# A change to a kernel

A Trainium2 kernel in Tile for eight cores. Each change is traced through the code before it is run; then its result is given, and at the end why.

## The inputs

From the reference program:

~~~python
kernel_name = 'mk_adaln_d1_jaxref_r8_4f4051'
~~~

The reference program's inputs, by name, type and shape, before any split over the cores:

~~~text
L0_attn_x: bfloat16 [4, 256, 256]
L0_attn_Wq: bfloat16 [256, 256]
L0_attn_bq: bfloat16 [256]
L0_attn_Wk: bfloat16 [256, 256]
L0_attn_bk: bfloat16 [256]
L0_attn_Wv: bfloat16 [256, 256]
L0_attn_bv: bfloat16 [256]
L0_attn_Wo: bfloat16 [256, 256]
L0_attn_bo: bfloat16 [256]
L0_ffn_w_router: bfloat16 [8, 256]
L0_ffn_wg: bfloat16 [8, 640, 256]
L0_ffn_wu: bfloat16 [8, 640, 256]
L0_ffn_wd: bfloat16 [8, 256, 640]
L0_ffn_sg: bfloat16 [2, 640, 256]
L0_ffn_su: bfloat16 [2, 640, 256]
L0_ffn_sd: bfloat16 [2, 256, 640]
L0_c: bfloat16 [4, 256]
L0_wmod: bfloat16 [256, 1536]
~~~

## The kernel

This version passes the check below.

~~~python
import math
from concourse import mybir, masks
import concourse.bass as bass
BF = mybir.dt.bfloat16
FH = mybir.dt.float16
F32 = mybir.dt.float32
AF = mybir.ActivationFunctionType
OP = mybir.AluOpType
AX = mybir.AxisListType
GROUPS = [list(range(8))]
ALL = ("core_a", "core_b", "hbm")
BIG = 1.0e9
WARM = 28
def input_shard_spec():
    return {
        "L0_attn_x": (("core_a", "core_b"), None, None),
        "L0_c": (("core_a", "core_b"), None),
        "L0_ffn_wg": (ALL, None, None),
        "L0_ffn_wu": (ALL, None, None),
        "L0_ffn_wd": (ALL, None, None),
        "L0_ffn_sg": ("core_a", ("core_b", "hbm"), None),
        "L0_ffn_su": ("core_a", ("core_b", "hbm"), None),
        "L0_ffn_sd": (None, ALL, None),
    }
class InOrder:
    pinned = True
    def __init__(self, tc, engine):
        self.tc, self.engine = tc, engine
    def __getattr__(self, name):
        call = getattr(self.engine, name)
        def ordered(*args, **kw):
            ins = call(*args, **kw)
            return self.tc.keep_in_program_order(ins) if InOrder.pinned else ins
        return ordered
def kernel(tc, ins, outs):
    nc = tc.nc
    pe, act, dve = (InOrder(tc, e) for e in (nc.tensor, nc.scalar, nc.vector))
    out = outs[0]
    x_d = ins["L0_attn_x"]
    with (
        tc.sbuf_pool(name="sb", bufs=1) as sb,
        tc.sbuf_pool(name="rot", bufs=2) as rot,
        tc.sbuf_pool(name="act3", bufs=4) as act3,
        tc.psum_pool(name="pS", bufs=3) as pS,
        tc.psum_pool(name="pX", bufs=1) as pX,
        tc.psum_pool(name="pP", bufs=2) as pP,
        tc.psum_pool(name="pM", bufs=1) as pM,
        tc.psum_pool(name="pW", bufs=1) as pW,
    ):
        def S(shape, dt=BF, name=None):
            return sb.tile(shape, dt, name=name)
        xt = S([128, 2, 256], name="xt")
        cT = S([128, 2], name="cT")
        wmod = S([128, 2, 1536], name="wmod")
        wm_d = ins["L0_wmod"].rearrange("(k p) n -> p k n", p=128)
        wn = {k: S([128, 2, 256], name="n" + k) for k in ("Wk", "Wq", "Wv", "Wo")}
        bcb = S([128, 2, 2], name="bcb")
        brow = {k: S([1, 256], name="r" + k) for k in ("bv", "bo")}
        sgn = S([80, 2, 256], name="sgn")
        sun = S([80, 2, 256], name="sun")
        sdn = S([64, 640], name="sdn")
        wgn = S([128, 5, 256], name="wgn")
        wun = S([128, 5, 256], name="wun")
        wdn = S([128, 2, 640], name="wdn")
        wrn = S([8, 256], name="wrn")
        def load_w(k):
            nc.sync.dma_start(out=wn[k][:], in_=ins["L0_attn_" + k].rearrange("(o p) c -> p o c", p=128))
        nc.scalar.dma_start(out=cT[:], in_=ins["L0_c"][0].rearrange("(k p) -> p k", p=128))
        nc.sync.dma_start(out=xt[:], in_=x_d[0].rearrange("(b p) f -> p b f", p=128))
        load_w("Wk")
        load_w("Wq")
        nc.sync.dma_start(out=wmod[:, :, 0:512], in_=wm_d[:, :, 0:512])
        load_w("Wv")
        for i, k in enumerate(("bk", "bq")):
            nc.sync.dma_start(out=bcb[:, i, :], in_=ins["L0_attn_" + k].rearrange("(g p) -> p g", p=128))
        nc.sync.dma_start(out=sgn[:], in_=ins["L0_ffn_sg"][0].rearrange("(n p) c -> p n c", p=80))
        nc.sync.dma_start(out=sun[:], in_=ins["L0_ffn_su"][0].rearrange("(n p) c -> p n c", p=80))
        nc.sync.dma_start(out=sdn[:], in_=ins["L0_ffn_sd"].rearrange("j h i -> (j h) i"))
        nc.sync.dma_start(out=brow["bv"][:], in_=ins["L0_attn_bv"].rearrange("(o h) -> o h", o=1))
        nc.sync.dma_start(out=wgn[:], in_=ins["L0_ffn_wg"][0].rearrange("(m p) c -> p m c", p=128))
        nc.sync.dma_start(out=wun[:], in_=ins["L0_ffn_wu"][0].rearrange("(m p) c -> p m c", p=128))
        nc.sync.dma_start(out=wdn[:], in_=ins["L0_ffn_wd"][0].rearrange("(o p) i -> p o i", p=128))
        nc.sync.dma_start(out=wmod[:, :, 512:1536], in_=wm_d[:, :, 512:1536])
        load_w("Wo")
        nc.sync.dma_start(out=brow["bo"][:], in_=ins["L0_attn_bo"].rearrange("(o h) -> o h", o=1))
        nc.sync.dma_start(out=wrn[:], in_=ins["L0_ffn_w_router"][:, :])
        zeros = S([128, 512], name="zeros")
        ones = S([1, 128], name="ones")
        nhalf = S([128, 2], F32, name="nhalf")
        warm = S([1, 1], F32, name="warm")
        dve.memset(ones[:], 1.0)
        dve.memset(zeros[:], 0.0)
        dve.memset(nhalf[:], -0.5)
        ebase = S([128, 8], F32, name="ebase")
        dve.memset(ebase[:], math.e)
        act.activation(warm[:], ones[:, 0:1], AF.Exp)
        identf = S([128, 128], F32, name="identf")
        ident = S([128, 128], name="ident")
        identh = S([128, 128], FH, name="identh")
        masks.make_identity(nc, identf[:])
        par_v = nc.vector.partition_id() % 2
        par_g = nc.gpsimd.partition_id() % 2
        srcS = S([128, 4, 128], name="srcS")
        maskS = S([128, 2, 128], name="maskS")
        nc.gpsimd.memset(srcS[:, 1, :], BIG)
        for i, sg_ in ((0, -1), (2, 1), (3, -1)):
            nc.gpsimd.affine_select(out=srcS[:, i, :], in_=zeros[:, 0:128], compare_op=OP.is_ge, fill=BIG, base=0,
                                    pattern=[[sg_, 128]], channel_multiplier=-sg_)
        def pm_tile():
            return pM.tile([128, 512], F32, name="pm")
        def pw_tile(dt=F32):
            return pW.tile([128, 512 if dt == F32 else 1024], dt, name="pw")
        count = {"ps": 0}
        def ps_tile(dt=F32):
            count["ps"] += 1
            pool = pX if count["ps"] % 4 == 0 else pS
            return pool.tile([128, 512 if dt == F32 else 1024], dt, name="ps")
        def pp_tile(dt=F32):
            return pP.tile([128, 512], dt, name="pp")
        def tps(dst_ps, src, np_in):
            pe.transpose(dst_ps, src, ident[0:np_in, 0:np_in])
        po = pm_tile()
        def fill(n, cols=128):
            for i in range(n):
                pe.matmul(po[:, 384:384 + cols], lhsT=zeros[:, 0:128], rhs=zeros[:, 0:cols], start=True, stop=True)
        fill(WARM)
        par_pe = nc.tensor.partition_id() % 2
        sc1 = S([128, 2], F32, name="sc1")
        scf = S([128, 2], F32, name="scf")
        scT = S([128, 2, 2], name="scT")
        modT = S([128, 8], F32, name="modT")
        st = S([128, 2, 6], F32, name="st")
        mv = S([128, 2, 2], F32, name="mv")
        rs = S([128, 2], F32, name="rs")
        xn = S([128, 2, 256], F32, name="xn")
        dve.tensor_scalar(sc1[:], cT[:], -1.0, 87.0, op0=OP.mult, op1=OP.min)
        act.activation(sc1[:], sc1[:], AF.Exp)
        dve.bn_stats(st[:, 0, :], xt[:, 0, :])
        dve.bn_stats(st[:, 1, :], xt[:, 1, :])
        dve.tensor_scalar(sc1[:], sc1[:], 1.0, None, op0=OP.add)
        dve.bn_aggr(mv[:, 0, :], st[:, 0, :])
        dve.bn_aggr(mv[:, 1, :], st[:, 1, :])
        dve.reciprocal(sc1[:], sc1[:])
        dve.tensor_scalar(rs[:], mv[:, :, 1:2].rearrange("p b o -> p (b o)"), 1e-5, None, op0=OP.add)
        tc.keep_in_program_order(nc.gpsimd.tensor_tensor(rs[:], rs[:], nhalf[:], op=OP.pow))
        nc.gpsimd.tensor_copy(maskS[:], srcS[:, bass.ds(par_g * 2, 2), :])
        dve.tensor_copy(ident[:], identf[:])
        dve.tensor_tensor(scf[:], cT[:], sc1[:], op=OP.mult)
        dve.tensor_copy(identh[:], identf[:])
        dve.tensor_copy(scT[:, :, 0], scf[:])
        dve.tensor_tensor(scT[:, :, 1], scf[:], scT[:, :, 0], op=OP.subtract)
        evm = S([128, 2], F32, name="evm")
        for t in range(2):
            dve.tensor_reduce(evm[:, t:t + 1], identf[:].rearrange("p (a t d) -> p t a d", t=2, d=16)[:, t],
                              axis=AX.XY, op=OP.add)
        dve.tensor_scalar(evm[:], evm[:], -0.25, None, op0=OP.mult)
        def mod_cols(base, pm):
            for n in range(4):
                for k in range(2):
                    for s in range(2):
                        pe.matmul(pm[:, n:n + 1], lhsT=wmod[:, k, base + n * 128:base + (n + 1) * 128],
                                  rhs=scT[:, k, s:s + 1], start=(k == 0 and s == 0), stop=(k == 1 and s == 1))
        def mod_evac(half, pm):
            dve.tensor_copy(modT[:, 4 * half:4 * half + 2], pm[:, 0:2])
            dve.tensor_scalar(modT[:, 4 * half + 2:4 * half + 4], pm[:, 2:4], 1.0, None, op0=OP.add)
        wT = {}
        def attn_weight(k, copy, pw):
            wT[k] = S([128, 2, 256], name="t" + k)
            for c in range(2):
                for o in range(2):
                    tps(pw[:, c * 256 + o * 128:c * 256 + (o + 1) * 128], wn[k][:, o, c * 128:(c + 1) * 128], 128)
            copy(wT[k][:].rearrange("p c o -> p (c o)"), pw[:, 0:512])
        attn_weight("Wk", act.copy, ps_tile(BF))
        attn_weight("Wq", act.copy, ps_tile(BF))
        mod_cols(0, po[:, 272:276])
        ph = [pp_tile() for c in range(2)]
        for b in range(2):
            dve.tensor_scalar(xn[:, b, :], xt[:, b, :], mv[:, b, 0:1], rs[:, b:b + 1], op0=OP.subtract, op1=OP.mult)
        mod_evac(0, po[:, 272:276])
        for b in range(2):
            for c in range(2):
                pe.transpose(ph[c][:, b * 128:(b + 1) * 128], xn[:, b, c * 128:(c + 1) * 128], identf[:])
        hf = S([128, 2, 256], F32, name="hf")
        hT = S([128, 2, 2, 256], name="hT")
        def hi_part(c):
            act.activation(hT[:, 0, c, :], ph[c][:, 0:256], AF.Identity, bias=modT[:, c:c + 1], scale=modT[:, 2 + c:3 + c])
        def f32_part(c):
            dve.tensor_scalar(hf[:, c, :], ph[c][:, 0:256], modT[:, 2 + c:3 + c], modT[:, c:c + 1], op0=OP.mult, op1=OP.add)
        bcol = S([128, 2, 2], F32, name="bcol")
        dve.tensor_copy(bcol[:], bcb[:])
        hi_part(0)
        f32_part(1)
        hi_part(1)
        f32_part(0)
        attn_weight("Wv", act.copy, ps_tile(BF))
        for c in (1, 0):
            dve.tensor_tensor(hT[:, 1, c, :], hf[:, c, :], hT[:, 0, c, :], op=OP.subtract)
        sgT = S([128, 2, 8, 160], name="sgT")
        suT = S([128, 2, 8, 160], name="suT")
        sdT = S([128, 10, 8, 32], name="sdT")
        sgm = S([128, 2, 160], name="sgm")
        sum_ = S([128, 2, 160], name="sum_")
        sdm = S([128, 10, 32], name="sdm")
        def shared_weights():
            pw = pw_tile(BF)
            for i, src in enumerate((sgn, sun)):
                for c in range(2):
                    for n in range(2):
                        o = i * 320 + c * 160 + n * 80
                        tps(pw[:, o:o + 80], src[:, n, c * 128:(c + 1) * 128], 80)
            for m in range(5):
                tps(pw[:, 640 + m * 64:640 + (m + 1) * 64], sdn[:, m * 128:(m + 1) * 128], 64)
            return pw
        def shared_gather(pw):
            act.copy(sgm[:].rearrange("p c i -> p (c i)"), pw[:, 0:320])
            act.copy(sum_[:].rearrange("p c i -> p (c i)"), pw[:, 320:640])
            act.copy(sdm[:].rearrange("p (j m) h -> p m j h", j=2),
                     pw[:, 640:960].rearrange("p (m j h) -> p m j h", m=5, j=2))
            with tc.collective(replica_groups=GROUPS, shared_outs=[sgT[:], suT[:], sdT[:]], sems=1, stream="w") as cc:
                inc = 0
                for dst, src in ((sgT, sgm), (suT, sum_), (sdT, sdm)):
                    inc += cc.remote_dma_broadcast_einops(dst[:], src[:], remote_sem=cc.sems[0], repeat="R p c i -> S p c R i")
                cc.wait_inc(cc.sems[0], inc, acquire=[sgT[:], suT[:], sdT[:]])
        wall = [S([128, 8, 768], name=f"wall{m}") for m in range(5)]
        wmine = [S([128, 768], name=f"wmine{m}") for m in range(5)]
        def piece(m, copy, pool=pw_tile):
            pw = pool(BF)
            for i, src in enumerate((wgn, wun)):
                for c in range(2):
                    tps(pw[:, i * 256 + c * 128:i * 256 + (c + 1) * 128], src[:, m, c * 128:(c + 1) * 128], 128)
            for o in range(2):
                tps(pw[:, 512 + o * 128:512 + (o + 1) * 128], wdn[:, o, m * 128:(m + 1) * 128], 128)
            copy(wmine[m][:], pw[:, 0:768])
            with tc.collective(replica_groups=GROUPS, shared_outs=[wall[m][:]], sems=1, stream=f"e{m}") as cc:
                inc = cc.remote_dma_broadcast_einops(wall[m][:], wmine[m][:], remote_sem=cc.sems[0], repeat="R p f -> S p R f")
                cc.wait_inc(cc.sems[0], inc, acquire=[wall[m][:]])
        pw_shared = shared_weights()
        fill(6)
        KT = S([128, 2, 256], F32, name="KT")
        QT = S([128, 2, 2, 128], F32, name="QT")
        Va = S([128, 2, 16, 33], FH, name="Va")
        nc.gpsimd.memset(Va[:, :, :, 16:17], 1.0)
        HL = [(0, 0), (0, 1), (1, 1), (1, 0)]
        pk, pq = {}, {}
        pvt = pp_tile()
        pv = [pvt[:, b * 256:(b + 1) * 256] for b in range(2)]
        def k_mm(g, i):
            s, c = HL[i]
            pe.matmul(pk[g][:, 0:256], lhsT=wT["Wk"][:, c, g * 128:(g + 1) * 128],
                      rhs=hT[:, s, c, :], start=(i == 0), stop=(i == 3))
        def q_mm(g, i):
            s, c = HL[i]
            pe.matmul(pq[g][:, 0:128], lhsT=wT["Wq"][:, c, g * 128:(g + 1) * 128],
                      rhs=hT[:, s, c, bass.ds(par_pe * 128, 128)], start=(i == 0), stop=(i == 3))
        def v_mm(b, i):
            s, c = HL[i]
            pe.matmul(pv[b], lhsT=hT[:, s, c, b * 128:(b + 1) * 128], rhs=wT["Wv"][:, c, :], start=False, stop=(b == 1 and i == 3))
        def qk_evac(g):
            act.activation(KT[:, g, :], pk[g][:, 0:256], AF.Identity, bias=bcol[:, 0, g:g + 1])
            for t in range(2):
                dve.tensor_scalar(QT[:, g, t, :], pq[g][:, 0:128], bcol[:, 1, g:g + 1], evm[:, t:t + 1],
                                  op0=OP.add, op1=OP.mult)
        for g in range(2):
            pk[g] = ps_tile()
            pq[g] = ps_tile()
        for b in range(2):
            pe.matmul(pv[b], lhsT=ones[:], rhs=brow["bv"][:], start=(b == 0), stop=False)
        for g in range(2):
            for i in range(2):
                k_mm(g, i)
            for i in range(2):
                q_mm(g, i)
        for i in range(2):
            v_mm(0, i)
        for g in range(2):
            for i in range(2, 4):
                k_mm(g, i)
            for i in range(2, 4):
                q_mm(g, i)
            qk_evac(g)
        for i in range(2, 4):
            v_mm(0, i)
        for i in range(4):
            v_mm(1, i)
        gab = S([128, 2, 256], F32, name="gab")
        gtmp = S([128, 2, 256], F32, name="gtmp")
        gpos = S([128, 2, 256], F32, name="gpos")
        scB = S([128, 2, 2, 128], name="scB")
        nc.gpsimd.tensor_copy(scB[:], scT[:].unsqueeze(3).to_broadcast([128, 2, 2, 128]))
        def gates_mm():
            pg = pw_tile()
            for i, base in ((0, 512), (1, 1280)):
                for k in range(2):
                    for s in range(2):
                        pe.matmul(pg[:, i * 256:(i + 1) * 256], lhsT=scB[:, k, s, :], rhs=wmod[:, k, base:base + 256],
                                  start=(k == 0 and s == 0), stop=(k == 1 and s == 1))
            return pg
        def gates_clamp(i):
            dve.tensor_scalar(gpos[:, i, :], gtmp[:, i, :], 0.0, None, op0=OP.is_ge)
            dve.tensor_scalar(gab[:, i, :], gtmp[:, i, :], -0.25, None, op0=OP.min)
            dve.tensor_scalar(gtmp[:, i, :], gtmp[:, i, :], 0.25, None, op0=OP.max)
            dve.copy_predicated(gab[:, i, :], gpos[:, i, :].bitcast(mybir.dt.uint32), gtmp[:, i, :])
        pss = {}
        def scores(units):
            for u in units:
                pss[u] = ps_tile()
            for t in range(2):
                for u in units:
                    g, j = u // 4, u % 4
                    pe.matmul(pss[u][:, t * 256:(t + 1) * 256], lhsT=QT[32 * j:32 * j + 32, g, t, :],
                              rhs=KT[32 * j:32 * j + 32, g, :], start=True, stop=True, tile_position=(32 * j, 0))
        scores((0, 1, 2, 3))
        for b in range(2):
            act.copy(Va[:, b, :, 0:16], pv[b].rearrange("p (h d) -> p h d", d=16))
        shared_gather(pw_shared)
        nm = S([128, 8, 2], F32, name="nm")
        P = S([128, 8, 2, 256], FH, name="P")
        PT = S([128, 8, 2, 2, 128], FH, name="PT")
        nS = S([128, 4, 2, 256], F32, name="nS")
        def row_max(u):
            for t in range(2):
                dve.tensor_tensor_reduce(out=nS[:, u % 4, t, :], in0=maskS[:].rearrange("p b k -> p (b k)"),
                                         in1=pss[u][:, t * 256:(t + 1) * 256], scale=1.0, scalar=3.0e38, op0=OP.add, op1=OP.min,
                                         accum_out=nm[:, u, t:t + 1])
        def exps(u):
            for t in range(2):
                act.activation(P[:, u, t, :], nS[:, u % 4, t, :], AF.Exp, bias=nm[:, u, t:t + 1], scale=-1.0)
        pts = {}
        def p_transpose(u):
            pts[u] = pp_tile(FH)
            for t in range(2):
                for b in range(2):
                    pe.transpose(pts[u][:, t * 256 + b * 128:t * 256 + (b + 1) * 128], P[:, u, t, b * 128:(b + 1) * 128], identh[:])
        def p_copy(u, copy):
            copy(PT[:, u].rearrange("p t b q -> p (t b q)"), pts[u][:])
        def values(u):
            for t in range(2):
                h = 2 * u + t
                for b in range(2):
                    pe.matmul(po[:, h * 17:(h + 1) * 17], lhsT=PT[:, u, t, b, :], rhs=Va[:, b, h, 0:17], start=(b == 0), stop=False)
                    pe.matmul(po[:, h * 17:h * 17 + 16], lhsT=PT[:, u, t, b, :], rhs=Va[:, b, h, 17:33], start=False, stop=(b == 1))
        def v_lo(b):
            dve.tensor_tensor(Va[:, b, :, 17:33], pv[b].rearrange("p (h d) -> p h d", d=16), Va[:, b, :, 0:16], op=OP.subtract)
        v_lo(0)
        v_lo(1)
        row_max(0)
        exps(0)
        piece(0, act.copy)
        row_max(1)
        mod_cols(768, po[:, 280:284])
        mod_evac(1, po[:, 280:284])
        exps(1)
        row_max(2)
        p_transpose(0)
        scores((4, 5))
        p_copy(0, dve.tensor_copy)
        exps(2)
        row_max(3)
        p_transpose(1)
        values(0)
        p_copy(1, dve.tensor_copy)
        attn_weight("Wo", act.copy, pw_tile(BF))
        exps(3)
        p_transpose(2)
        scores((6, 7))
        row_max(4)
        exps(4)
        p_copy(2, dve.tensor_copy)
        values(1)
        p_transpose(3)
        row_max(5)
        pg = gates_mm()
        exps(5)
        p_copy(3, dve.tensor_copy)
        values(2)
        p_transpose(4)
        row_max(6)
        act.copy(gtmp[:].rearrange("p i f -> p (i f)"), pg[:])
        exps(6)
        values(3)
        p_copy(4, dve.tensor_copy)
        fill(4)
        p_transpose(5)
        row_max(7)
        exps(7)
        act.activation(warm[:], ones[:, 0:1], AF.Silu)
        values(4)
        p_copy(5, dve.tensor_copy)
        fill(4)
        p_transpose(6)
        values(5)
        p_copy(6, dve.tensor_copy)
        gates_clamp(0)
        p_transpose(7)
        values(6)
        p_copy(7, dve.tensor_copy)
        piece(1, act.copy, ps_tile)
        values(7)
        ob = S([128, 256], F32, name="ob")
        rcp = S([128, 16], F32, name="rcp")
        pov = po[:, 0:272].rearrange("p (h d) -> p h d", d=17)
        dve.reciprocal(rcp[:], pov[:, :, 16:17].rearrange("p h o -> p (h o)"))
        dve.tensor_tensor(ob[:].rearrange("p (h d) -> p h d", d=16), pov[:, :, 0:16],
                          rcp[:].unsqueeze(2).to_broadcast([128, 16, 16]), op=OP.mult)
        oT = S([128, 2, 2, 128], name="oT")
        fill(6)
        pot = [ps_tile() for c in range(2)]
        for c in range(2):
            pe.transpose(pot[c][:, 0:128], ob[:, c * 128:(c + 1) * 128], identf[:])
            act.copy(oT[:, 0, c, :], pot[c][:, 0:128])
        for c in range(2):
            dve.tensor_tensor(oT[:, 1, c, :], pot[c][:, 0:128], oT[:, 0, c, :], op=OP.subtract)
        px = pm_tile()
        pe.matmul(px[:, 0:256], lhsT=ones[:], rhs=brow["bo"][:], start=True, stop=False)
        for i, (s, c) in enumerate(((0, 0), (0, 1), (1, 0), (1, 1))):
            pe.matmul(px[:, 0:256], lhsT=oT[:, s, c, :], rhs=wT["Wo"][:, c, :], start=False, stop=(i == 3))
        piece(2, act.copy, ps_tile)
        wrT = S([128, 2, 8], F32, name="wrT")
        wrf = S([8, 256], F32, name="wrf")
        nc.gpsimd.tensor_copy(wrf[:], wrn[:])
        prw = ps_tile()
        for c in range(2):
            pe.transpose(prw[:, c * 8:(c + 1) * 8], wrf[:, c * 128:(c + 1) * 128], identf[0:8, 0:8])
        act.copy(wrT[:].rearrange("p c e -> p (c e)"), prw[:, 0:16])
        x1 = S([128, 256], F32, name="x1")
        dve.tensor_tensor(x1[:], px[:, 0:256], gab[:, 0, :], op=OP.mult)
        dve.tensor_tensor(x1[:], x1[:], xt[:, bass.ds(par_v, 1), :].rearrange("p o f -> p (o f)"), op=OP.add)
        pf = pp_tile()
        def fill2(n):
            for i in range(n):
                pe.matmul(pf[:, 0:128], lhsT=oT[:, 0, 0, :], rhs=oT[:, 0, 1, :], start=True, stop=True)
        st2 = S([128, 6], F32, name="st2")
        mv2 = S([128, 2], F32, name="mv2")
        rs2 = S([128, 1], F32, name="rs2")
        dve.bn_stats(st2[:], x1[:])
        dve.bn_aggr(mv2[:], st2[:])
        dve.tensor_scalar(rs2[:], mv2[:, 1:2], 1e-5, None, op0=OP.add)
        tc.keep_in_program_order(nc.gpsimd.tensor_tensor(rs2[:], rs2[:], nhalf[:, 0:1], op=OP.pow))
        gates_clamp(1)
        piece(3, act.copy)
        fill2(4)
        piece(4, act.copy, ps_tile)
        fill2(4)
        xn2 = S([128, 256], F32, name="xn2")
        dve.tensor_scalar(xn2[:], x1[:], mv2[:, 0:1], rs2[:], op0=OP.subtract, op1=OP.mult)
        h2b = S([128, 2, 128], name="h2b")
        h2f = S([128, 2, 128], F32, name="h2f")
        ph2 = [pp_tile() for c in range(2)]
        for c in range(2):
            pe.transpose(ph2[c][:, 0:128], xn2[:, c * 128:(c + 1) * 128], identf[:])
        act.activation(h2b[:, 0, :], ph2[0][:, 0:128], AF.Identity, bias=modT[:, 4:5], scale=modT[:, 6:7])
        dve.tensor_scalar(h2b[:, 1, :], ph2[1][:, 0:128], modT[:, 7:8], modT[:, 5:6], op0=OP.mult, op1=OP.add)
        act.activation(h2f[:, 0, :], ph2[0][:, 0:128], AF.Identity, bias=modT[:, 4:5], scale=modT[:, 6:7])
        dve.tensor_scalar(h2f[:, 1, :], ph2[1][:, 0:128], modT[:, 7:8], modT[:, 5:6], op0=OP.mult, op1=OP.add)
        sgf = sgT[:].rearrange("p c r i -> p c (r i)")
        suf = suT[:].rearrange("p c r i -> p c (r i)")
        sdf = sdT[:].rearrange("p m r h -> p m (r h)")
        prl = pw_tile()
        for c in range(2):
            pe.matmul(prl[:, 0:8], lhsT=h2f[:, c, :], rhs=wrT[:, c, :], start=(c == 0), stop=(c == 1))
        ysh = pm_tile()
        accs = {"s": ysh[:, 0:256]}
        opened, left = set(), {}
        def bank_of(e):
            return "s" if e == "s" else (e // 2 if e < 6 else e)
        def chunk(e, m):
            if e == "s":
                return ([sgf[:, c, m * 128:(m + 1) * 128] for c in range(2)], [suf[:, c, m * 128:(m + 1) * 128] for c in range(2)], sdf[:, m, :])
            return ([wall[m][:, e, c * 128:(c + 1) * 128] for c in range(2)],
                    [wall[m][:, e, 256 + c * 128:256 + (c + 1) * 128] for c in range(2)], wall[m][:, e, 512:768])
        seq = [("s", m) for m in range(10)] + [(e, m) for m in range(2) for e in range(8)] + [(e, m) for e in range(8) for m in range(2, 5)]
        groups = [seq[i:i + 2] for i in range(0, len(seq), 2)]
        for e, m in seq:
            left[bank_of(e)] = left.get(bank_of(e), 0) + 1
        pgu, acts = {}, {}
        def gate_up(k):
            pgu[k] = pS.tile([128, 512], F32, name="ps")
            for i, (e, m) in enumerate(groups[k]):
                for c in range(2):
                    pe.matmul(pgu[k][:, i * 128:(i + 1) * 128], lhsT=chunk(e, m)[0][c], rhs=h2b[:, c, :], start=(c == 0), stop=(c == 1))
            for i, (e, m) in enumerate(groups[k]):
                for c in range(2):
                    pe.matmul(pgu[k][:, 256 + i * 128:256 + (i + 1) * 128], lhsT=chunk(e, m)[1][c], rhs=h2b[:, c, :], start=(c == 0), stop=(c == 1))
        def glu(k):
            gs = rot.tile([128, 256], BF, name="gs")
            acts[k] = act3.tile([128, 256], BF, name="act")
            act.activation(gs[:], pgu[k][:, 0:256], AF.Silu)
            dve.tensor_tensor(acts[k][:], gs[:], pgu[k][:, 256:512], op=OP.mult)
        def down(k):
            done = []
            for i, (e, m) in enumerate(groups[k]):
                if e not in accs:
                    if e == 0:
                        t = pX.tile([128, 512], F32, name="ps")
                        accs[0], accs[1] = t[:, 0:256], t[:, 256:512]
                    elif e < 6:
                        t = pp_tile()
                        accs[e], accs[e + 1] = t[:, 0:256], t[:, 256:512]
                    else:
                        accs[e] = (pm_tile() if e == 6 else pw_tile())[:, 0:256]
                b = bank_of(e)
                left[b] -= 1
                pe.matmul(accs[e], lhsT=acts[k][:, i * 128:(i + 1) * 128], rhs=chunk(e, m)[2], start=(b not in opened), stop=(left[b] == 0))
                opened.add(b)
                if left[b] == 0:
                    done.append(b)
            return done
        sc = S([128, 8], F32, name="sc")
        top = S([128, 8], F32, name="top")
        rep = S([128, 8], F32, name="rep")
        dn = S([128, 1], F32, name="dn")
        comb = S([128, 8], F32, name="comb")
        t2 = S([128, 256], F32, name="t2")
        rgb = S([128, 256], F32, name="rgb")
        acc = S([128, 256], F32, name="acc")
        ofin = S([128, 256], name="ofin")
        def router1():
            dve.tensor_scalar(sc[:], prl[:, 0:8], -1.0, 87.0, op0=OP.mult, op1=OP.min)
            tc.keep_in_program_order(nc.gpsimd.tensor_tensor(sc[:], ebase[:], sc[:], op=OP.pow))
        def router2():
            dve.tensor_scalar(sc[:], sc[:], 1.0, None, op0=OP.add)
            dve.reciprocal(sc[:], sc[:])
            dve.max(top[:], sc[:])
        def router3():
            dve.tensor_tensor(dn[:], top[:, 0:1], top[:, 1:2], op=OP.add)
            dve.memset(top[:, 2:8], -5.0)
            dve.reciprocal(dn[:], dn[:])
        def router4():
            dve.match_replace(rep[:], top[:], sc[:], -1.0)
            dve.tensor_scalar(rep[:], rep[:], 0.0, None, op0=OP.is_lt)
            dve.scalar_tensor_tensor(comb[:], sc[:], dn[:], rep[:], op0=OP.mult, op1=OP.mult)
        def combine(b):
            if b == "s":
                dve.tensor_tensor(acc[:], accs["s"], rgb[:], op=OP.add)
                return
            for e in ((2 * b, 2 * b + 1) if b < 3 else (b,)):
                queue.append(e)
        def combine_one():
            e = queue.pop(0)
            dve.scalar_tensor_tensor(acc[:], accs[e], comb[:, e:e + 1], acc[:], op0=OP.mult, op1=OP.add)
        def recip(i):
            dve.reciprocal(rgb[:, i * 64:(i + 1) * 64], gab[:, 1, i * 64:(i + 1) * 64])
        queue = []
        side = {0: router1, 1: lambda: recip(0), 2: lambda: recip(1), 3: lambda: recip(2), 4: lambda: recip(3),
                5: lambda: dve.tensor_tensor(rgb[:], x1[:], rgb[:], op=OP.mult), 7: router2, 8: router3, 9: router4}
        for k in range(len(groups) + 2):
            if k < len(groups):
                gate_up(k)
                glu(k)
            if k in side:
                side[k]()
            if queue:
                combine_one()
            if k >= 2:
                for b in down(k - 2):
                    combine(b)
        while queue:
            combine_one()
        dve.tensor_tensor(ofin[:], acc[:], gab[:, 1, :], op=OP.mult)
        oall = S([128, 8, 256], name="oall")
        with tc.collective(replica_groups=GROUPS, shared_outs=[oall[:]], sems=1, stream="o") as cc:
            inc = cc.remote_dma_broadcast_einops(oall[:], ofin[:], remote_sem=cc.sems[0], repeat="R p f -> S p R f")
            cc.wait_inc(cc.sems[0], inc, acquire=[oall[:]])
        nc.sync.dma_start(out=out.rearrange("b s f -> (b s) f").rearrange("(r p) f -> p r f", p=128), in_=oall[:])
~~~

## The check

Each version is built for the chip and then run in the instruction-level simulator with its race detector on. The run must end, and the outputs must be finite and agree with the reference within bounds. A version can fail by a data race, a semaphore race, a deadlock, NaN or inf, wrong values, a read of memory that it has not written, or a refusal by the build. The simulator fills memory that was never written with NaN and refuses most reads of bytes that still belong to an earlier tile. Tile gives a tile its slot at its first write; tiles of one tag take their slots in the order in which the code first writes them, while other ready work may be reordered; a deadlock over slots is found when the kernel is built. The race detector takes semaphore waits and drains, with what follows from them, as order. Queue order serves between TensorE's matmuls and transposes, except in the row-tile case below; on another engine it does not order a compute instruction's write after an earlier compute instruction's read, whatever the distance. It also counts as data races, when nothing orders them, two engines on one PSUM bank and 32-partition quadrant, reads included; two matmuls from different row tiles of one tiling mode into one bank and quadrant; and two Pool instructions in which different Q7 cores both read or both write the same 16 partitions, the cores being counted from each operand's start partition. A wait on an engine's compute instruction covers its earlier compute instructions. Most reads of SBUF or PSUM bytes last written under another tensor's name are refused, padding included.

## Change 1, to the kernel above

~~~diff
--- before.py
+++ after.py
@@ -71,12 +71,9 @@
         load_w("Wq")
         nc.sync.dma_start(out=wmod[:, :, 0:512], in_=wm_d[:, :, 0:512])
         load_w("Wv")
-        for i, k in enumerate(("bk", "bq")):
-            nc.sync.dma_start(out=bcb[:, i, :], in_=ins["L0_attn_" + k].rearrange("(g p) -> p g", p=128))
         nc.sync.dma_start(out=sgn[:], in_=ins["L0_ffn_sg"][0].rearrange("(n p) c -> p n c", p=80))
         nc.sync.dma_start(out=sun[:], in_=ins["L0_ffn_su"][0].rearrange("(n p) c -> p n c", p=80))
         nc.sync.dma_start(out=sdn[:], in_=ins["L0_ffn_sd"].rearrange("j h i -> (j h) i"))
-        nc.sync.dma_start(out=brow["bv"][:], in_=ins["L0_attn_bv"].rearrange("(o h) -> o h", o=1))
         nc.sync.dma_start(out=wgn[:], in_=ins["L0_ffn_wg"][0].rearrange("(m p) c -> p m c", p=128))
         nc.sync.dma_start(out=wun[:], in_=ins["L0_ffn_wu"][0].rearrange("(m p) c -> p m c", p=128))
         nc.sync.dma_start(out=wdn[:], in_=ins["L0_ffn_wd"][0].rearrange("(o p) i -> p o i", p=128))
@@ -113,10 +110,12 @@
         count = {"ps": 0}
         def ps_tile(dt=F32):
             count["ps"] += 1
-            pool = pX if count["ps"] % 4 == 0 else pS
+            pool = pX if count["ps"] % 4 == 0 and "fill" not in count else pS
             return pool.tile([128, 512 if dt == F32 else 1024], dt, name="ps")
         def pp_tile(dt=F32):
             return pP.tile([128, 512], dt, name="pp")
+        def pp_tile_b(dt=BF):
+            return pP.tile([128, 1024], dt, name="pp")
         def tps(dst_ps, src, np_in):
             pe.transpose(dst_ps, src, ident[0:np_in, 0:np_in])
         po = pm_tile()
@@ -135,6 +134,9 @@
         xn = S([128, 2, 256], F32, name="xn")
         dve.tensor_scalar(sc1[:], cT[:], -1.0, 87.0, op0=OP.mult, op1=OP.min)
         act.activation(sc1[:], sc1[:], AF.Exp)
+        for i, k in enumerate(("bk", "bq")):
+            act.dma_start(out=bcb[:, i, :], in_=ins["L0_attn_" + k].rearrange("(g p) -> p g", p=128))
+        act.dma_start(out=brow["bv"][:], in_=ins["L0_attn_bv"].rearrange("(o h) -> o h", o=1))
         dve.bn_stats(st[:, 0, :], xt[:, 0, :])
         dve.bn_stats(st[:, 1, :], xt[:, 1, :])
         dve.tensor_scalar(sc1[:], sc1[:], 1.0, None, op0=OP.add)
@@ -178,7 +180,7 @@
             dve.tensor_scalar(xn[:, b, :], xt[:, b, :], mv[:, b, 0:1], rs[:, b:b + 1], op0=OP.subtract, op1=OP.mult)
         mod_evac(0, po[:, 272:276])
         for b in range(2):
-            for c in range(2):
+            for c in (1, 0):
                 pe.transpose(ph[c][:, b * 128:(b + 1) * 128], xn[:, b, c * 128:(c + 1) * 128], identf[:])
         hf = S([128, 2, 256], F32, name="hf")
         hT = S([128, 2, 2, 256], name="hT")
@@ -186,15 +188,17 @@
             act.activation(hT[:, 0, c, :], ph[c][:, 0:256], AF.Identity, bias=modT[:, c:c + 1], scale=modT[:, 2 + c:3 + c])
         def f32_part(c):
             dve.tensor_scalar(hf[:, c, :], ph[c][:, 0:256], modT[:, 2 + c:3 + c], modT[:, c:c + 1], op0=OP.mult, op1=OP.add)
+        def lo_part(c):
+            dve.tensor_tensor(hT[:, 1, c, :], hf[:, c, :], hT[:, 0, c, :], op=OP.subtract)
         bcol = S([128, 2, 2], F32, name="bcol")
         dve.tensor_copy(bcol[:], bcb[:])
+        hi_part(1)
+        f32_part(1)
         hi_part(0)
-        f32_part(1)
-        hi_part(1)
+        lo_part(1)
         f32_part(0)
         attn_weight("Wv", act.copy, ps_tile(BF))
-        for c in (1, 0):
-            dve.tensor_tensor(hT[:, 1, c, :], hf[:, c, :], hT[:, 0, c, :], op=OP.subtract)
+        lo_part(0)
         sgT = S([128, 2, 8, 160], name="sgT")
         suT = S([128, 2, 8, 160], name="suT")
         sdT = S([128, 10, 8, 32], name="sdT")
@@ -235,12 +239,12 @@
                 inc = cc.remote_dma_broadcast_einops(wall[m][:], wmine[m][:], remote_sem=cc.sems[0], repeat="R p f -> S p R f")
                 cc.wait_inc(cc.sems[0], inc, acquire=[wall[m][:]])
         pw_shared = shared_weights()
-        fill(6)
+        shared_gather(pw_shared)
         KT = S([128, 2, 256], F32, name="KT")
         QT = S([128, 2, 2, 128], F32, name="QT")
         Va = S([128, 2, 16, 33], FH, name="Va")
         nc.gpsimd.memset(Va[:, :, :, 16:17], 1.0)
-        HL = [(0, 0), (0, 1), (1, 1), (1, 0)]
+        HL = [(0, 1), (0, 0), (1, 1), (1, 0)]
         pk, pq = {}, {}
         pvt = pp_tile()
         pv = [pvt[:, b * 256:(b + 1) * 256] for b in range(2)]
@@ -263,42 +267,28 @@
         for g in range(2):
             pk[g] = ps_tile()
             pq[g] = ps_tile()
-        for b in range(2):
-            pe.matmul(pv[b], lhsT=ones[:], rhs=brow["bv"][:], start=(b == 0), stop=False)
         for g in range(2):
-            for i in range(2):
+            for i in range(4):
                 k_mm(g, i)
-            for i in range(2):
-                q_mm(g, i)
-        for i in range(2):
-            v_mm(0, i)
-        for g in range(2):
-            for i in range(2, 4):
-                k_mm(g, i)
-            for i in range(2, 4):
                 q_mm(g, i)
             qk_evac(g)
-        for i in range(2, 4):
-            v_mm(0, i)
-        for i in range(4):
-            v_mm(1, i)
         gab = S([128, 2, 256], F32, name="gab")
         gtmp = S([128, 2, 256], F32, name="gtmp")
         gpos = S([128, 2, 256], F32, name="gpos")
         scB = S([128, 2, 2, 128], name="scB")
         nc.gpsimd.tensor_copy(scB[:], scT[:].unsqueeze(3).to_broadcast([128, 2, 2, 128]))
-        def gates_mm():
-            pg = pw_tile()
-            for i, base in ((0, 512), (1, 1280)):
+        def gates_mm(i, base, pg):
+            if True:
                 for k in range(2):
                     for s in range(2):
                         pe.matmul(pg[:, i * 256:(i + 1) * 256], lhsT=scB[:, k, s, :], rhs=wmod[:, k, base:base + 256],
                                   start=(k == 0 and s == 0), stop=(k == 1 and s == 1))
-            return pg
-        def gates_clamp(i):
+        def clamp_a(i):
             dve.tensor_scalar(gpos[:, i, :], gtmp[:, i, :], 0.0, None, op0=OP.is_ge)
             dve.tensor_scalar(gab[:, i, :], gtmp[:, i, :], -0.25, None, op0=OP.min)
+        def clamp_b(i):
             dve.tensor_scalar(gtmp[:, i, :], gtmp[:, i, :], 0.25, None, op0=OP.max)
+        def clamp_c(i):
             dve.copy_predicated(gab[:, i, :], gpos[:, i, :].bitcast(mybir.dt.uint32), gtmp[:, i, :])
         pss = {}
         def scores(units):
@@ -311,8 +301,10 @@
                               rhs=KT[32 * j:32 * j + 32, g, :], start=True, stop=True, tile_position=(32 * j, 0))
         scores((0, 1, 2, 3))
         for b in range(2):
-            act.copy(Va[:, b, :, 0:16], pv[b].rearrange("p (h d) -> p h d", d=16))
-        shared_gather(pw_shared)
+            pe.matmul(pv[b], lhsT=ones[:], rhs=brow["bv"][:], start=(b == 0), stop=False)
+        for b in range(2):
+            for i in range(4):
+                v_mm(b, i)
         nm = S([128, 8, 2], F32, name="nm")
         P = S([128, 8, 2, 256], FH, name="P")
         PT = S([128, 8, 2, 2, 128], FH, name="PT")
@@ -341,69 +333,82 @@
                     pe.matmul(po[:, h * 17:h * 17 + 16], lhsT=PT[:, u, t, b, :], rhs=Va[:, b, h, 17:33], start=False, stop=(b == 1))
         def v_lo(b):
             dve.tensor_tensor(Va[:, b, :, 17:33], pv[b].rearrange("p (h d) -> p h d", d=16), Va[:, b, :, 0:16], op=OP.subtract)
+        def v_hi(b):
+            act.copy(Va[:, b, :, 0:16], pv[b].rearrange("p (h d) -> p h d", d=16))
+        row_max(0)
+        exps(0)
+        v_hi(0)
+        v_hi(1)
+        row_max(1)
+        exps(1)
+        p_transpose(0)
+        row_max(2)
+        exps(2)
         v_lo(0)
         v_lo(1)
-        row_max(0)
-        exps(0)
         piece(0, act.copy)
-        row_max(1)
+        scores((4, 5))
+        p_copy(0, dve.tensor_copy)
+        row_max(3)
+        exps(3)
+        p_transpose(1)
         mod_cols(768, po[:, 280:284])
         mod_evac(1, po[:, 280:284])
-        exps(1)
-        row_max(2)
-        p_transpose(0)
-        scores((4, 5))
-        p_copy(0, dve.tensor_copy)
-        exps(2)
-        row_max(3)
-        p_transpose(1)
+        p_copy(1, dve.tensor_copy)
         values(0)
-        p_copy(1, dve.tensor_copy)
-        attn_weight("Wo", act.copy, pw_tile(BF))
-        exps(3)
         p_transpose(2)
         scores((6, 7))
         row_max(4)
+        attn_weight("Wo", act.copy, pw_tile(BF))
         exps(4)
         p_copy(2, dve.tensor_copy)
         values(1)
         p_transpose(3)
         row_max(5)
-        pg = gates_mm()
         exps(5)
+        pg = pw_tile()
+        gates_mm(0, 512, pg)
         p_copy(3, dve.tensor_copy)
         values(2)
         p_transpose(4)
+        gates_mm(1, 1280, pg)
         row_max(6)
-        act.copy(gtmp[:].rearrange("p i f -> p (i f)"), pg[:])
         exps(6)
+        p_copy(4, dve.tensor_copy)
         values(3)
-        p_copy(4, dve.tensor_copy)
-        fill(4)
         p_transpose(5)
         row_max(7)
+        act.copy(gtmp[:].rearrange("p i f -> p (i f)"), pg[:])
         exps(7)
         act.activation(warm[:], ones[:, 0:1], AF.Silu)
+        pf = pX.tile([128, 512], F32, name="ps")
+        count["fill"] = 1
+        def fill2(n):
+            for i in range(n):
+                pe.matmul(pf[:, 0:128], lhsT=hT[:, 0, 0, 0:128], rhs=hT[:, 0, 1, 0:128], start=True, stop=True)
+        p_copy(5, dve.tensor_copy)
         values(4)
-        p_copy(5, dve.tensor_copy)
-        fill(4)
+        fill2(4)
         p_transpose(6)
+        p_copy(6, dve.tensor_copy)
         values(5)
-        p_copy(6, dve.tensor_copy)
-        gates_clamp(0)
+        fill2(4)
+        clamp_a(0)
         p_transpose(7)
+        p_copy(7, dve.tensor_copy)
         values(6)
-        p_copy(7, dve.tensor_copy)
-        piece(1, act.copy, ps_tile)
+        piece(1, act.copy, pw_tile)
         values(7)
+        fill2(16)
         ob = S([128, 256], F32, name="ob")
         rcp = S([128, 16], F32, name="rcp")
         pov = po[:, 0:272].rearrange("p (h d) -> p h d", d=17)
+        clamp_b(0)
         dve.reciprocal(rcp[:], pov[:, :, 16:17].rearrange("p h o -> p (h o)"))
         dve.tensor_tensor(ob[:].rearrange("p (h d) -> p h d", d=16), pov[:, :, 0:16],
                           rcp[:].unsqueeze(2).to_broadcast([128, 16, 16]), op=OP.mult)
+        clamp_c(0)
         oT = S([128, 2, 2, 128], name="oT")
-        fill(6)
         pot = [ps_tile() for c in range(2)]
         for c in range(2):
             pe.transpose(pot[c][:, 0:128], ob[:, c * 128:(c + 1) * 128], identf[:])
@@ -413,8 +418,10 @@
         px = pm_tile()
         pe.matmul(px[:, 0:256], lhsT=ones[:], rhs=brow["bo"][:], start=True, stop=False)
         for i, (s, c) in enumerate(((0, 0), (0, 1), (1, 0), (1, 1))):
+            if i == 2:
+                fill2(2)
             pe.matmul(px[:, 0:256], lhsT=oT[:, s, c, :], rhs=wT["Wo"][:, c, :], start=False, stop=(i == 3))
-        piece(2, act.copy, ps_tile)
+        piece(2, act.copy, pp_tile_b)
         wrT = S([128, 2, 8], F32, name="wrT")
         wrf = S([8, 256], F32, name="wrf")
         nc.gpsimd.tensor_copy(wrf[:], wrn[:])
@@ -425,10 +432,6 @@
         x1 = S([128, 256], F32, name="x1")
         dve.tensor_tensor(x1[:], px[:, 0:256], gab[:, 0, :], op=OP.mult)
         dve.tensor_tensor(x1[:], x1[:], xt[:, bass.ds(par_v, 1), :].rearrange("p o f -> p (o f)"), op=OP.add)
-        pf = pp_tile()
-        def fill2(n):
-            for i in range(n):
-                pe.matmul(pf[:, 0:128], lhsT=oT[:, 0, 0, :], rhs=oT[:, 0, 1, :], start=True, stop=True)
         st2 = S([128, 6], F32, name="st2")
         mv2 = S([128, 2], F32, name="mv2")
         rs2 = S([128, 1], F32, name="rs2")
@@ -436,28 +439,29 @@
         dve.bn_aggr(mv2[:], st2[:])
         dve.tensor_scalar(rs2[:], mv2[:, 1:2], 1e-5, None, op0=OP.add)
         tc.keep_in_program_order(nc.gpsimd.tensor_tensor(rs2[:], rs2[:], nhalf[:, 0:1], op=OP.pow))
-        gates_clamp(1)
+        clamp_a(1)
         piece(3, act.copy)
-        fill2(4)
-        piece(4, act.copy, ps_tile)
-        fill2(4)
+        fill2(12)
+        piece(4, act.copy, pp_tile_b)
+        fill2(12)
         xn2 = S([128, 256], F32, name="xn2")
         dve.tensor_scalar(xn2[:], x1[:], mv2[:, 0:1], rs2[:], op0=OP.subtract, op1=OP.mult)
+        clamp_b(1)
         h2b = S([128, 2, 128], name="h2b")
         h2f = S([128, 2, 128], F32, name="h2f")
-        ph2 = [pp_tile() for c in range(2)]
+        ph2 = [ps_tile() for c in range(2)]
         for c in range(2):
             pe.transpose(ph2[c][:, 0:128], xn2[:, c * 128:(c + 1) * 128], identf[:])
+        fill2(8)
         act.activation(h2b[:, 0, :], ph2[0][:, 0:128], AF.Identity, bias=modT[:, 4:5], scale=modT[:, 6:7])
         dve.tensor_scalar(h2b[:, 1, :], ph2[1][:, 0:128], modT[:, 7:8], modT[:, 5:6], op0=OP.mult, op1=OP.add)
         act.activation(h2f[:, 0, :], ph2[0][:, 0:128], AF.Identity, bias=modT[:, 4:5], scale=modT[:, 6:7])
         dve.tensor_scalar(h2f[:, 1, :], ph2[1][:, 0:128], modT[:, 7:8], modT[:, 5:6], op0=OP.mult, op1=OP.add)
+        clamp_c(1)
         sgf = sgT[:].rearrange("p c r i -> p c (r i)")
         suf = suT[:].rearrange("p c r i -> p c (r i)")
         sdf = sdT[:].rearrange("p m r h -> p m (r h)")
         prl = pw_tile()
-        for c in range(2):
-            pe.matmul(prl[:, 0:8], lhsT=h2f[:, c, :], rhs=wrT[:, c, :], start=(c == 0), stop=(c == 1))
         ysh = pm_tile()
         accs = {"s": ysh[:, 0:256]}
         opened, left = set(), {}
@@ -515,6 +519,8 @@
         acc = S([128, 256], F32, name="acc")
         ofin = S([128, 256], name="ofin")
         def router1():
+            for c in range(2):
+                pe.matmul(prl[:, 0:8], lhsT=h2f[:, c, :], rhs=wrT[:, c, :], start=(c == 0), stop=(c == 1))
             dve.tensor_scalar(sc[:], prl[:, 0:8], -1.0, 87.0, op0=OP.mult, op1=OP.min)
             tc.keep_in_program_order(nc.gpsimd.tensor_tensor(sc[:], ebase[:], sc[:], op=OP.pow))
         def router2():
~~~

### Trace

1. Hunks in order.
 - The `bk`, `bq` and `bv` loads move from `nc.sync` to `act.dma_start`, after the first Exp.
 - `ps_tile` stops using `pX` once `"fill"` is in `count`. `pp_tile_b` adds a [128,1024] BF tile under tag `pp`.
 - `ph` transposes run c=1 first. `hi_part`/`f32_part`/`lo_part` are reordered.
 - `shared_gather` moves ahead of the K/Q work and `fill(6)` goes. `HL` is permuted, and the K, Q and V matmuls are regrouped, V after `scores((0,1,2,3))`.
 - `gates_mm` and the clamp are split. The attention sequence is reordered.
 - `pf` moves from `pP` to `pX`, with `hT` operands. Pieces 1, 2 and 4 change pool, as does `ph2`.
 - The router matmuls move into `router1`.

2. DMA move. `bcb` and `brow["bv"]` are still written whole. Does a reader come first? `dve.tensor_copy(bcol[:], bcb[:])` and the `ones`/`brow["bv"]` matmuls stand later in the code, so Tile makes both wait for the DMA. The ACT queue is a legal HWDGE issuer per the Trainium skill (DMA: Bandwidth & Descriptors). The wrapper passes the returned instruction to `keep_in_program_order`; no printed line bars a DMA there. The DMA itself waits for nothing that comes later.

3. PSUM banks: 3+1+2+1+1 = 8, unchanged. `pp_tile_b` is 1024×2 = 2048 bytes, exactly one bank.

4. LayerNorm part. `ph[1]` is now first written before `ph[0]`; do two slots suffice? `pP` has 2 and both are free, so yes. `lo_part(1)` reads `hf[:,1]` and `hT[:,0,1]`, written by `f32_part(1)` and `hi_part(1)` just before it. `lo_part(0)` follows `f32_part(0)` and `hi_part(0)`. ACT and DVE both read `ph[c]`; Tile's bank tracker orders them within one tensor.

5. `shared_gather` early. It reads `pw_shared`, filled by PE in the line before, and writes `sgm`, `sum_`, `sdm`, used only there. Its collective has its own stream `"w"` and one semaphore, with the same counts; every core sends before it waits, and it still precedes piece 0. No circular wait arises.

6. K/Q/V. `HL[0]=(0,1)` starts with i=0, and all four pairs remain, so the sums are the same terms. `k_mm` and `q_mm` interleave but sit in separate tiles. For V, b=0's bias has `start=True` and clears the bank's bits; b=1's bias has `start=False` on columns 256–511, bits clear, so it overwrites. The v_mm calls then add. The Trainium skill (PSUM) states this first-flag rule. The stop comes at b=1, i=3, the last.

7. `ps` numbering: Wk 1, Wq 2, Wv 3 (`pS`); pk0 4 (`pX`); pq0, pk1, pq1 5–7 (`pS`); pss0 8 (`pX`); pss1–3 9–11 (`pS`); pss4 12 (`pX`); pss5–7 13–15 (`pS`). pq0, pk1 and pq1 wait for the weight copies, earlier on ACT. pss0–3 wait for `qk_evac`, earlier in every queue. pss4 waits for `row_max(0)`, pss5 for a release in `pS` such as `row_max(1)`; both precede any DVE instruction needing later PE work. pss6 and pss7 need `row_max(2)` and `row_max(3)`; the latter follows `p_copy(0)`, which needs `p_transpose(0)`, well before `scores((6,7))`. Row tiles reusing a bank are separated by a DVE reader.

8. `pP` order: ph1, ph0, pvt, pts0, pts1, ... Can pvt and pts hold each other? pts0 takes the second `ph` slot, free after `f32_part(0)`. pts1 needs pvt or pts0 released. `v_lo(1)` waits for `v_hi`, which stands after `exps(0)` on ACT and needs only the V matmuls, already ahead on PE. `p_copy(0)` comes next on DVE and `p_transpose(1)` after that on PE. Middle trip: pts4 needs `p_copy(2)`, which needs `p_transpose(2)`; both earlier. Last: pts7 needs `p_copy(5)`, ahead of it. Piece 2 and piece 4 then reuse slots freed by `p_copy(6)`, `p_copy(7)`, or by piece 2's own ACT copy, and accs[2] and accs[4] follow both copies.

9. `pW` order: shared, piece 0, Wo, pg, piece 1, piece 3, prl, accs[7]. Each predecessor's reader precedes the next writer: the ACT copies run shared, piece 0 (after `exps(2)`), Wo (before `exps(4)`), `gtmp` (after `exps(6)`), piece 1. Does the `gtmp` copy require PE work queued behind piece 1? It needs `gates_mm(1, 1280, pg)`, before `p_transpose(5)`; piece 1 stands after `values(6)`. Closed. The two halves of pg each finish before the next start flag, so cleared bits harm no open sum.

10. `po`. `mod_cols(768, ...)` with its start flags precedes `values(0)`, and each later head's four matmuls are consecutive, so no open group is cleared. `mod_evac(1)` reads the same bank as the following `values(0)`; Tile orders this pair. Each `p_copy(u)` stands before `values(u)`.

11. `pf`. First write is `fill2(4)` after `values(4)`; the only `pX` holder then is pss4, read by `row_max(4)`. Does any later `ps_tile` ask for `pX`? `count["fill"] = 1` is set earlier, so pot0, pot1, prw, ph2[0] and ph2[1] all go to `pS`. With three slots, ph2[0] and ph2[1] need two earlier tiles read out, by ACT copies or the `oT` subtraction, all queued earlier. accs[0] takes `pX` after the last `fill2(8)`, on the same PE queue. `hT` is finite and fully written. `fill2(2)` inside the px group touches another bank, so its start flag leaves px's bits alone.

12. Clamp split: `clamp_a` derives gpos and gab from raw gtmp, `clamp_b` then alters gtmp, and `clamp_c` merges. For i=0 all three precede `x1`; for i=1 `clamp_c(1)` precedes `recip(0)` and the last product. Values are unchanged.

13. Router: prl is written at k=0 by `router1`, then read at once by DVE. h2f and wrT are ready; `router2` at k=7 still follows. accs[7] is first written many groups later, after prl's reader.

14. `nS` reuse: `row_max(4)` rewrites `nS[:,0]` after `exps(0)`, a dependency Tile sees. `row_max(7)` rewrites `nS[:,3]` after `exps(3)`.

15. Weighing. No fault was found. The riskiest new access is `pf` holding `pX` while `ps_tile` continues; `"fill" not in count` closes it, and the pvt/pts rotation is closed by `v_lo(1)` standing before `p_copy(0)`. What remains is doubt over the ACT DMA under the in-order wrapper. The forecast is a pass.

Verdict before the run: it passes the check (chance of passing: 86 in 100).

### Result

The version passed the check.

## Why change 1 passed

A near version deadlocked:

~~~text
concourse.bass_interp.DeadlockException: Deadlock detected!
Tile ps_764 (needed by I-766, InstMatmult from kernel.py::32) is waiting for a slot of tag 'ps' (without tag= or offset=, a tile's tag is its name) of pool 'pX' (bufs=1); all of that tag's slots are held by ps_569.
If the tiles on a line above must be live at the same time, raise bufs= for their tag or give some of them another tag.
Core 0, ins I-767, InstMatmult from kernel.py::32 deadlocked waiting for instruction I-766, InstMatmult from kernel.py::32 to start in instruction I-767
[cut]
~~~

From that version to this one:

~~~diff
--- before.py
+++ after.py
@@ -111,5 +111,5 @@
         def ps_tile(dt=F32):
             count["ps"] += 1
-            pool = pX if count["ps"] % 4 == 0 else pS
+            pool = pX if count["ps"] % 4 == 0 and "fill" not in count else pS
             return pool.tile([128, 512 if dt == F32 else 1024], dt, name="ps")
         def pp_tile(dt=F32):
@@ -382,5 +382,6 @@
         exps(7)
         act.activation(warm[:], ones[:, 0:1], AF.Silu)
-        pf = ps_tile()
+        pf = pX.tile([128, 512], F32, name="ps")
+        count["fill"] = 1
         def fill2(n):
             for i in range(n):
~~~

The easiest place to break was `pX`, with `bufs=1`, while `pf` lives from the `fill2(4)` after `values(4)` to the `fill2(8)` after the `ph2` transposes. A tile keeps its slot until its last access, and PE is pinned to program order.

In the near version `pf = ps_tile()` was the 16th `ps_tile` call, so `pf` already got `pX`. Then `pot` took 17 and 18, `prw` 19 and `ph2[0]` 20, and 20 % 4 == 0 asks for `pX` again. The first `ph2` transpose waits for `pf`'s release, but `fill2(8)` is queued behind it. The message fits: `ps_764` waits for tag `ps` of `pX`, held by `ps_569`. It names no source tiles, but by the count `ph2[0]` alone asks for `pX` while `pf` lives, and the other `pX` requests are the same in the version that passed, so these are `ph2[0]` and `pf`; I-766 and I-767 would be the two transposes.

Here `pf` takes `pX` directly and `count["fill"] = 1` makes `"fill" not in count` false, so `pot`, `prw` and `ph2` all go to `pS`. Without the guard `pot[0]`, now call 16, would ask for `pX` (not run). `accs[0]` takes `pX` only after the last `fill2`. The rule comes from the code and the message.

On a chip. No chip run of this version is shown, and a pass in the simulator leaves that open.

The trace in hindsight. The forecast was right. Step 11 decided it: it asks whether a later `ps_tile` wants `pX` while `pf` lives, and closes it with `count["fill"] = 1`; it does not number the calls that would collide (`pot[0]`, 16, and `ph2[1]`, 20).

False: step 1, "after the first Exp": the loads follow the second Exp, `act.activation(sc1[:], sc1[:], AF.Exp)`; the `warm` one comes first. Step 5, "every core sends before it waits": `cc.wait_inc` executes nothing there and holds no engine; later readers of `sgT`, `suT` and `sdT` wait.

Step 2 left the wrapped DMA to unseen builder behaviour; the pass settles that doubt for the build and simulator. Slot orders in steps 7 to 9 recount correctly.

To carry over. When a long-lived PSUM tile takes a one-slot pool that a counter also hands out, number every later call of that counter up to the tile's last access and check that none asks for the same pool.
